# Recovery-variable accumulator (`p_sum`) start moved from ScalarE and GpSimd onto VectorE, with the related semaphore counts renumbered

A Trainium2 kernel in raw Bass, reviewed for correctness before it was run.

## The reference

~~~python
import numpy as np
import jax
import jax.numpy as jnp
def _softmax(x, axis=-1):
    return jax.nn.softmax(x, axis=axis)
def _gelu(x):
    return jax.nn.gelu(x, approximate=True)
def _silu(x):
    return jax.nn.silu(x)
def _sigmoid(x):
    return jax.nn.sigmoid(x)
def _layernorm(x, axis=-1, eps=1e-05):
    m = jnp.mean(x, axis=axis, keepdims=True)
    v = jnp.var(x, axis=axis, keepdims=True)
    return (x - m) / jnp.sqrt(v + eps)
def _scatter_add(tgt, idx, src, axis=0):
    return tgt.at[idx].add(src)
def _segment_sum(src, seg, n):
    return jax.ops.segment_sum(src, seg, n)
kernel_name = 'mk_cond_resid_d2_seqx_r4_178309'
def setup_inputs(seed: int=0):
    np.random.seed(seed)
    _w = jnp.asarray
    def _rec_inputs():
        import jax
        import jax.numpy as jnp
        _rk = jax.random.key(seed)
        x = 8.748e-05 + 1 * jax.random.normal(jax.random.fold_in(_rk, 1), (128, 64, 512), jnp.float32)
        _lenS = 64 - jax.random.randint(jax.random.fold_in(_rk, 7), (128,), 0, max(1, 64 // 4) + 1, jnp.int32)
        _lenS2 = 64 - jax.random.randint(jax.random.fold_in(_rk, 8), (128,), 0, max(1, 64 // 4) + 1, jnp.int32)
        cond_2048 = -9.80646e-05 + 1.00041 * jax.random.normal(jax.random.fold_in(_rk, 11), (128, 512), jnp.float32)
        return (x, cond_2048)
    x, cond_2048 = _rec_inputs()
    def _L0_cond_setup():
        import jax, jax.numpy as jnp
        import numpy as np
        DT = 0.01
        EPSILON = 0.08
        ALPHA = 0.7
        BETA = 0.8
        CLAMP = 20.0
        B, T, N = (64, 128, 512)
        def _derivative(q, p, drive, coupling, bias):
            i_couple = jnp.tanh(q) @ coupling.T
            dq = q - q ** 3 / 3.0 - p + drive + i_couple + bias
            dp = EPSILON * (q + ALPHA - BETA * p)
            return (dq, dp)
        def _rk4_step(q, p, drive, coupling, bias):
            dq1, dp1 = _derivative(q, p, drive, coupling, bias)
            dq2, dp2 = _derivative(q + 0.5 * DT * dq1, p + 0.5 * DT * dp1, drive, coupling, bias)
            dq3, dp3 = _derivative(q + 0.5 * DT * dq2, p + 0.5 * DT * dp2, drive, coupling, bias)
            dq4, dp4 = _derivative(q + DT * dq3, p + DT * dp3, drive, coupling, bias)
            q_next = q + DT / 6.0 * (dq1 + 2 * dq2 + 2 * dq3 + dq4)
            p_next = p + DT / 6.0 * (dp1 + 2 * dp2 + 2 * dp3 + dp4)
            q_next = jnp.clip(q_next, -CLAMP, CLAMP)
            p_next = jnp.clip(p_next, -CLAMP, CLAMP)
            return (q_next, p_next)
        key = jax.random.key(seed)
        k1, k2, k3, k4 = jax.random.split(key, 4)
        return {'q0': jax.random.normal(k1, (B, N), dtype=jnp.float32), 'p0': jax.random.normal(k2, (B, N), dtype=jnp.float32), 'input_drive_seq': jax.random.normal(k3, (B, T, N), dtype=jnp.float32), 'coupling': jax.random.normal(k4, (N, N), dtype=jnp.float32) * 0.01, 'bias': jnp.zeros((N,), dtype=jnp.float32)}
    _L0_cond_all = _L0_cond_setup()
    _L0_cond_in = {k: v for k, v in _L0_cond_all.items() if k in ('coupling', 'bias')}
    del _L0_cond_all
    def _L1_cond_setup():
        import jax, jax.numpy as jnp
        import numpy as np
        HEADS = 16
        EPS = 1e-06
        def _rms_norm(x, g):
            xf = x.astype(jnp.float32)
            y = xf * jax.lax.rsqrt(jnp.mean(xf * xf, axis=-1, keepdims=True) + EPS)
            return y.astype(x.dtype) * g
        key = jax.random.key(seed)
        ks = jax.random.split(key, 6)
        b, n, dim, emb_dim = (4, 512, 512, 512)
        d_head = dim // HEADS
        return {'x': jax.random.normal(ks[0], (b, n, dim), jnp.float32), 'emb': jax.random.normal(ks[1], (b, 1, emb_dim), jnp.float32), 'W_emb': jax.random.normal(ks[2], (emb_dim, 2 * dim), jnp.float32) * emb_dim ** (-0.5), 'b_emb': jnp.zeros((2 * dim,), jnp.float32), 'g_norm': jnp.ones((dim,), jnp.float32), 'W_qkv': jax.random.normal(ks[3], (dim, 3 * dim), jnp.float32) * dim ** (-0.5), 'g_q': jnp.ones((d_head,), jnp.float32), 'g_k': jnp.ones((d_head,), jnp.float32), 'W_out': jax.random.normal(ks[4], (dim, dim), jnp.float32) * dim ** (-0.5)}
    _L1_cond_all = _L1_cond_setup()
    _L1_cond_in = {k: v for k, v in _L1_cond_all.items() if k in ('W_emb', 'b_emb', 'g_norm', 'W_qkv', 'g_q', 'g_k', 'W_out')}
    del _L1_cond_all
    return {'x': x, 'cond_2048': cond_2048, 'L0_cond_coupling': _L0_cond_in['coupling'], 'L0_cond_bias': _L0_cond_in['bias'], 'L1_cond_W_emb': _L1_cond_in['W_emb'], 'L1_cond_b_emb': _L1_cond_in['b_emb'], 'L1_cond_g_norm': _L1_cond_in['g_norm'], 'L1_cond_W_qkv': _L1_cond_in['W_qkv'], 'L1_cond_g_q': _L1_cond_in['g_q'], 'L1_cond_g_k': _L1_cond_in['g_k'], 'L1_cond_W_out': _L1_cond_in['W_out']}
def reference(x, cond_2048, L0_cond_coupling, L0_cond_bias, L1_cond_W_emb, L1_cond_b_emb, L1_cond_g_norm, L1_cond_W_qkv, L1_cond_g_q, L1_cond_g_k, L1_cond_W_out):
    import jax
    import jax.numpy as jnp
    def _L0_cond_ref(q0, p0, input_drive_seq, coupling, bias):
        import jax, jax.numpy as jnp
        import numpy as np
        DT = 0.01
        EPSILON = 0.08
        ALPHA = 0.7
        BETA = 0.8
        CLAMP = 20.0
        B, T, N = (64, 128, 512)
        def _derivative(q, p, drive, coupling, bias):
            i_couple = jnp.tanh(q) @ coupling.T
            dq = q - q ** 3 / 3.0 - p + drive + i_couple + bias
            dp = EPSILON * (q + ALPHA - BETA * p)
            return (dq, dp)
        def _rk4_step(q, p, drive, coupling, bias):
            dq1, dp1 = _derivative(q, p, drive, coupling, bias)
            dq2, dp2 = _derivative(q + 0.5 * DT * dq1, p + 0.5 * DT * dp1, drive, coupling, bias)
            dq3, dp3 = _derivative(q + 0.5 * DT * dq2, p + 0.5 * DT * dp2, drive, coupling, bias)
            dq4, dp4 = _derivative(q + DT * dq3, p + DT * dp3, drive, coupling, bias)
            q_next = q + DT / 6.0 * (dq1 + 2 * dq2 + 2 * dq3 + dq4)
            p_next = p + DT / 6.0 * (dp1 + 2 * dp2 + 2 * dp3 + dp4)
            q_next = jnp.clip(q_next, -CLAMP, CLAMP)
            p_next = jnp.clip(p_next, -CLAMP, CLAMP)
            return (q_next, p_next)
        drive_tbn = jnp.swapaxes(input_drive_seq, 0, 1)
        def scan_fn(carry, drive):
            q, p = carry
            q, p = _rk4_step(q, p, drive, coupling, bias)
            return ((q, p), q)
        (_, _), q_trace_tbn = jax.lax.scan(scan_fn, (q0, p0), drive_tbn)
        return jnp.swapaxes(q_trace_tbn, 0, 1)
    def _L1_cond_ref(x, emb, W_emb, b_emb, g_norm, W_qkv, g_q, g_k, W_out):
        import jax, jax.numpy as jnp
        import numpy as np
        HEADS = 16
        EPS = 1e-06
        def _rms_norm(x, g):
            xf = x.astype(jnp.float32)
            y = xf * jax.lax.rsqrt(jnp.mean(xf * xf, axis=-1, keepdims=True) + EPS)
            return y.astype(x.dtype) * g
        b, n, dim = x.shape
        h = HEADS
        d = dim // h
        scale_shift = emb @ W_emb + b_emb
        scale, shift = jnp.split(scale_shift, 2, axis=-1)
        xn = _rms_norm(x, g_norm) * (1.0 + scale) + shift
        qkv = xn @ W_qkv
        qkv = qkv.reshape(b, n, 3, h, d)
        q, k, v = jnp.moveaxis(qkv, 2, 0)
        q = jnp.swapaxes(q, 1, 2)
        k = jnp.swapaxes(k, 1, 2)
        v = jnp.swapaxes(v, 1, 2)
        q = _rms_norm(q, g_q)
        k = _rms_norm(k, g_k)
        logits = jnp.einsum('bhqd,bhkd->bhqk', q, k) * d ** (-0.5)
        attn = jax.nn.softmax(logits, axis=-1)
        o = jnp.einsum('bhqk,bhkd->bhqd', attn, v)
        o = jnp.swapaxes(o, 1, 2).reshape(b, n, dim)
        return o + o @ W_out
    x = x + _L0_cond_ref(cond_2048, cond_2048, x, L0_cond_coupling, L0_cond_bias)
    x = x + _L1_cond_ref(x, cond_2048[:, None, :], L1_cond_W_emb, L1_cond_b_emb, L1_cond_g_norm, L1_cond_W_qkv, L1_cond_g_q, L1_cond_g_k, L1_cond_W_out)
    return x
_drawn_inputs = setup_inputs
def setup_inputs(seed=0):
    import zlib
    import numpy as np
    out = dict(_drawn_inputs(seed))
    spreads = {'L0_cond_bias': (0.0, 0.1),
     'L1_cond_b_emb': (0.0, 0.1),
     'L1_cond_g_norm': (1.0, 0.2),
     'L1_cond_g_q': (1.0, 0.6),
     'L1_cond_g_k': (1.0, 0.6)}
    factors = {}
    for name, (base, spread) in spreads.items():
        noise = np.random.default_rng([zlib.crc32(name.encode()), seed]).standard_normal(out[name].shape)
        drawn = base * np.exp(spread * noise) if base else spread * noise
        out[name] = jnp.asarray(drawn.astype(out[name].dtype))
    for name, factor in factors.items():
        out[name] = (out[name] * factor).astype(out[name].dtype)
    return out
~~~

## The kernel before

This version passed the check below.

Parts that the change does not touch are left out, as marked.

~~~python
from contextlib import ExitStack
import numpy as np
import concourse.bass as bass
from concourse import mybir
F32 = mybir.dt.float32
F32R = mybir.dt.float32r
I32 = mybir.dt.int32
ALU = mybir.AluOpType
ACT = mybir.ActivationFunctionType
AX = mybir.AxisListType
P = 128
DT, EPSILON, ALPHA, BETA, CLAMP = 0.01, 0.08, 0.7, 0.8, 20.0
HEADS, EPS = 16, 1e-6
STAGES = 4
P_SHIFT = ALPHA / BETA
def rk4_weights():
    q1, q2, q3, q4, p, drive = np.eye(6)
    half = 0.5 * DT
    def dp(q, p_stage):
        return EPSILON * (q - BETA * p_stage)
    p2 = p + half * dp(q1, p)
    p3 = p + half * dp(q2, p2)
    p4 = p + DT * dp(q3, p3)
    p_next = p + DT / 6.0 * (dp(q1, p) + 2 * dp(q2, p2) + 2 * dp(q3, p3) + dp(q4, p4))
    base = [
        q1 + half * (drive - p),
        q1 + half * (drive - p2),
# ... lines 28 to 30 left out
    step = [half, half, DT, DT / 6.0]
    return step, [[float(v) for v in b] for b in base], [float(v) for v in p_next]
def fhn_attention_kernel(nc, x, cond, coupling, bias, w_emb, b_emb, g_norm, w_qkv, g_q, g_k, w_out, out):
    B, T, N = x.shape
    C = N // P
    D = N // HEADS
    HG = P // D
    G = HEADS // HG
    HP = HEADS // 2
    PAIRS = B * T // P
    assert B == P and 2 * T == P and C * P == N and G == C
    A_STEP, BASE, P_NEXT = rk4_weights()
    Q1, Q2, Q3, Q4, PP, DR = range(6)
    NEWTON_STEPS = 3
    ROOT_OPS = 4 + 3 * NEWTON_STEPS
    COMBOS = 9
    x1_scratch = nc.dram_tensor("x1_scratch", (B, T, N), F32, kind="Internal").ap()
    qk_scratch = nc.dram_tensor("qk_scratch", (B, T, 2 * N), F32, kind="Internal").ap()
    v_scratch = nc.dram_tensor("v_scratch", (B, 2, T, N), F32, kind="Internal").ap()
    with ExitStack() as ctx:
        def sb(name, shape, dt=F32):
            return ctx.enter_context(nc.sbuf_tensor(name, shape, dt))
        def sem(name):
            return ctx.enter_context(nc.semaphore(name))
        psum = ctx.enter_context(nc.psum_tensor("psum", [P, 8, 512], F32))
        ps_couple, ps_qT, ps_cube, ps_tanh, ps_xnT = (psum[:, n, :] for n in range(5))
        ps_qkv = [psum[:, 5 + n, :] for n in range(3)]
        ps_QT, ps_KT, ps_O, ps_Y = psum[:, 0, :], psum[:, 1, :], psum[:, 6, :], psum[:, 7, :]
# ... lines 59 to 75 left out
        wout_hi = sb("wout_hi", [P, C, N], F32R)
        wout_lo = sb("wout_lo", [P, C, N], F32R)
        q = [sb(f"q{s + 1}", [P, N]) for s in range(STAGES)]
        p_state = sb("p_state", [P, N])
        p_sum = sb("p_sum", [P, N])
        qraw = sb("qraw", [P, N])
        b_term = sb("b_term", [P, N])
        tanh_hi = sb("tanh_hi", [P, N], F32R)
        tanh_lo = sb("tanh_lo", [P, N], F32R)
        x_in = [sb(f"x_in{k}", [P, N]) for k in range(2)]
        drive = sb("drive", [P, N])
        drive_s = [sb(f"drive_s{n}", [P, N]) for n in range(3)]
        q1_s = [sb(f"q1_s{s}", [P, N]) for s in range(STAGES)]
        base_all = sb("base_all", [P, STAGES * N])
        base = [base_all[:, s * N:(s + 1) * N] for s in range(STAGES)]
        p_s3 = sb("p_s3", [P, N])
        p_s = [base[0], base[1], base[2], p_s3[:, :], p_sum[:, :]]
        x1 = sb("x1", [P, N])
        sq_dump = condT[:, :, :].rearrange("p c n -> p (c n)")
        sumsq = sb("sumsq", [P, 1])
        sumsq_eps = sb("sumsq_eps", [P, 1])
        minus_half = sb("minus_half", [P, 1])
        eps_col = sb("eps_col", [P, 1])
        rms = sb("rms", [P, 1])
        xg = sb("xg", [P, N])
        xn = sb("xn", [P, N])
        xnT_hi = sb("xnT_hi", [P, C, P], F32R)
        xnT_lo = sb("xnT_lo", [P, C, P], F32R)
        head_sum = sb("head_sum", [P, 2 * HEADS])
# ... lines 105 to 117 left out
        PT = base_all[:, 0:2 * N].rearrange("p (h n) -> p h n", h=HP)
# ... lines 119 to 122 left out
        QT = sb("QT", [P, G, P])
# ... lines 124 to 127 left out
        cond_in, couple_in, wqkv_in, wout_in, wemb_in, rows_in, gcols_in = (
            sem(n) for n in ("cond_in", "couple_in", "wqkv_in", "wout_in", "wemb_in", "rows_in", "gcols_in"))
        ident_zero, ident_ready, zeros_ready = sem("ident_zero"), sem("ident_ready"), sem("zeros_ready")
        coupT_ready, coup_hi_ready, coup_split = sem("coupT_ready"), sem("coup_hi_ready"), sem("coup_split")
        condT_done, condT_copied = sem("condT_done"), sem("condT_copied")
        emb_done, emb_read, emb_step = sem("emb_done"), sem("emb_read"), sem("emb_step")
        wqkv_hi_ready, wqkv_split = sem("wqkv_hi_ready"), sem("wqkv_split")
        wout_hi_ready, wout_split = sem("wout_hi_ready"), sem("wout_split")
        bias_ready, gqk_ready, gqk_step = sem("bias_ready"), sem("gqk_ready"), sem("gqk_step")
        q_ready, qT_ready, tanh_hi_ready, tanh_ready, tanh_lo_ready, coupled = (
            sem(n) for n in ("q_ready", "qT_ready", "tanh_hi_ready", "tanh_ready", "tanh_lo_ready", "coupled"))
        sq_ready, cube_ready, b_ready, combos = sem("sq_ready"), sem("cube_ready"), sem("b_ready"), sem("combos")
        drive_ready, drive_s_ready, p_s_ready, q1_s_ready = (
            sem(n) for n in ("drive_ready", "drive_s_ready", "p_s_ready", "q1_s_ready"))
        pd_ready, base_ready, p_sum_ready, qk_copied = sem("pd_ready"), sem("base_ready"), sem("p_sum_ready"), sem("qk_copied")
        x_loaded = [sem(f"x_loaded{k}") for k in range(2)]
        x1_ready, x1_stored, sumsq_ready, rms_ready, xg_ready, xn_ready, xnT_ready = (
            sem(n) for n in ("x1_ready", "x1_stored", "sumsq_ready", "rms_ready", "xg_ready", "xn_ready", "xnT_ready"))
        xnT_hi_ready, xnT_lo_ready, qkv_done = sem("xnT_hi_ready"), sem("xnT_lo_ready"), sem("qkv_done")
        half_ready, sumsq_eps_ready = sem("half_ready"), sem("sumsq_eps_ready")
        v_ready, qk_stored, v_stored = sem("v_ready"), sem("qk_stored"), sem("v_stored")
        qk_loaded, v_loaded, x1_loaded, y_stored = (
            [sem(f"{n}{k}") for k in range(2)] for n in ("qk_loaded", "v_loaded", "x1_loaded", "y_stored"))
        QKT_ready, QT_copied, KT_copied, S_ready, max_ready, shifted_ready, probs_ready = (
            sem(n) for n in ("QKT_ready", "QT_copied", "KT_copied", "S_ready", "max_ready", "shifted_ready", "probs_ready"))
        qk_sq_ready, qk_sum_ready, qk_root, qkn_ready = (
            sem(n) for n in ("qk_sq_ready", "qk_sum_ready", "qk_root", "qkn_ready"))
        sum_ready, rcp_ready, PT_ready, PT_copied, O_ready, o_ready, oT_ready = (
            sem(n) for n in ("sum_ready", "rcp_ready", "PT_ready", "PT_copied", "O_ready", "o_ready", "oT_ready"))
        oT_hi_ready, oT_lo_ready, Y_ready, resid_ready, y_ready = (
            sem(n) for n in ("oT_hi_ready", "oT_lo_ready", "Y_ready", "resid_ready", "y_ready"))
        coupling_nat = stage_w[:, :, 0:N]
        wemb_nat = stage_w[:, :, N:3 * N]
# ... lines 161 to 165 left out
        def _(sp):
# ... lines 167 to 187 left out
            def store_qk(t):
                sp.wait_ge(qk_copied, t + 1)
                sp.dma_start(qk_scratch[:, rows(t), :].rearrange("b o n -> b (o n)"), qk_row[:, :]).then_inc(qk_stored, 16)
            def store_v(t):
# ... lines 192 to 256 left out
        def _(pe):
            def couple(n):
# ... lines 259 to 268 left out
                mm.then_inc(coupled, 1)
            def transpose_q(src, ready, count):
                pe.wait_ge(ready, count)
                for c in range(C):
                    mm = pe.transpose(ps_qT[:, c * P:(c + 1) * P], src[:, c * P:(c + 1) * P], ident[:, :])
                mm.then_inc(qT_ready, 1)
            PRODUCTS = [(a, w, c) for a, w in ((xnT_hi, wqkv_hi), (xnT_hi, wqkv_lo), (xnT_lo, wqkv_hi)) for c in range(C)]
            def project(t, lo, hi):
                for j in range(lo, hi):
                    part, r = divmod(j, len(PRODUCTS))
                    a, w, c = PRODUCTS[r]
                    if j == 0:
                        pe.wait_ge(xnT_lo_ready, t + 1)
                        if not (isinstance(t, int) and t == 0):
                            pe.wait_ge(qk_copied, t)
                    if r == 0 and part == 2 and not (isinstance(t, int) and t == 0):
                        pe.wait_ge(v_ready, t)
# ... lines 286 to 313 left out
            BEFORE, AFTER = (5, 5, 5, 5), (5, 2, 5, 4)
            FIRST = (BEFORE[2] + AFTER[2] + BEFORE[3] + AFTER[3], 36 - BEFORE[1] - AFTER[1], 0, BEFORE[2] + AFTER[2])
            assert FIRST[0] + BEFORE[0] + AFTER[0] == FIRST[1]
            def step(t, ahead, fill_two, fill_one):
                n = t * STAGES
                for s in range(STAGES):
# ... lines 320 to 368 left out
            def attend(i, k, m, first):
                if not first:
                    pe.wait_ge(oT_lo_ready, i)
                pe.wait_ge(PT_copied, i + 1)
# ... lines 373 to 384 left out
            def project_out(i, fresh=False):
                if not fresh:
                    pe.wait_ge(y_ready, i)
                for j, (a, w) in enumerate(((oT_hi, wout_hi), (oT_hi, wout_lo), (oT_lo, wout_hi))):
# ... lines 389 to 392 left out
                    for c in range(C):
                        mm = pe.matmul(ps_Y, a[:, c, :], w[:, c, :], start=(j == 0 and c == 0), stop=(j == 2 and c == C - 1))
                mm.then_inc(Y_ready, 1)
            def pair(i, k, m, first=False, fresh=False, score=True, qk=True):
# ... lines 397 to 399 left out
                if qk:
                    transpose_qk(i + 2)
                if not first:
                    project_out(i - 1, fresh)
                transpose_o(i)
                if score:
                    transpose_probs(i + 1)
            pe.wait_ge(qk_copied, T)
            pe.wait_ge(v_ready, T)
            transpose_qk(0)
# ... lines 410 to 422 left out
        def _(act):
            def square_q(n, src):
                act.wait_ge(q_ready, n + 1)
                act.activation(ps_cube, src, ACT.Square).then_inc(sq_ready, 1)
            def tanh(n):
                act.wait_ge(qT_ready, n + 1)
                act.activation(tanh_hi[:, :], ps_qT, ACT.Tanh).then_inc(tanh_hi_ready, 1)
                act.activation(ps_tanh, ps_qT, ACT.Tanh).then_inc(tanh_ready, 1)
            def scale_drive(t, first=False):
                act.wait_ge(drive_ready, t + 1)
                if not first:
                    act.wait_ge(pd_ready, 4 * t)
                for n, f in enumerate((BASE[0][DR], BASE[2][DR], BASE[3][DR])):
                    o = act.activation(drive_s[n][:, :], drive[:, :], ACT.Copy, scale=f)
                o.then_inc(drive_s_ready, 1)
            def scale_p(t, lo, hi, first=False):
                if lo == 0:
                    act.wait_ge(combos, COMBOS * t - 2 if not first else 1)
                for s in range(lo, hi):
                    if s == 3 and not first:
                        act.wait_ge(pd_ready, 4 * t)
                    w = P_NEXT[PP] if s == STAGES else BASE[s][PP]
                    act.activation(p_s[s], p_state[:, :], ACT.Copy, scale=w).then_inc(p_s_ready, 1)
            def scale_q1(t, lo, hi, first=False):
                if lo == 0 and not first:
                    act.wait_ge(base_ready, 4 * t)
                for s in range(lo, hi):
                    w = (BASE[1][Q1], P_NEXT[Q1], BASE[2][Q1], BASE[3][Q1])[s]
                    act.activation(q1_s[s][:, :], q[0][:, :], ACT.Copy, scale=w).then_inc(q1_s_ready, 1)
            def square_x1(t):
                act.wait_ge(x1_ready, t + 1)
                act.activation(sq_dump, x1[:, :], ACT.Square, accum_out=sumsq[:, :]).then_inc(sumsq_ready, 1)
            def copy_qk(t, first=False):
                act.wait_ge(qkv_done, 3 * t + 2)
                if not first:
                    act.wait_ge(qk_stored, 16 * t)
                act.activation(qk_row[:, :], psum[:, 5:7, :].rearrange("p a n -> p (a n)"), ACT.Copy).then_inc(qk_copied, 1)
            def split_xnT(t):
                act.wait_ge(xnT_ready, t + 1)
                act.activation(xnT_hi[:, :, :].rearrange("p c n -> p (c n)"), ps_xnT, ACT.Copy).then_inc(xnT_hi_ready, 1)
            def copy_v(t, first=False):
                act.wait_ge(qkv_done, 3 * t + 3)
                if not first:
                    act.wait_ge(v_stored, 16 * t)
                else:
                    act.wait_ge(zeros_ready, 1)
                v = ps_qkv[2].rearrange("p (h e d) -> p h e d", e=2, d=D)
                for e in range(2):
                    o = act.activation(v_row[:, e, :].rearrange("p (h e d) -> p h e d", e=2, d=D)[:, :, e, :],
                                       v[:, :, e, :], ACT.Copy)
                o.then_inc(v_ready, 1)
            for c in range(C):
                act.wait_ge(coupT_ready, c + 1)
                act.activation(couple_hi[:, c, :], psum[:, c, :], ACT.Copy).then_inc(coup_hi_ready, 1)
            act.wait_ge(condT_done, 1)
            act.activation(condT[:, :, :].rearrange("p c n -> p (c n)"), psum[:, 4, :], ACT.Copy).then_inc(condT_copied, 1)
            act.wait_ge(coup_split, C)
            scale_p(0, 0, 3, first=True)
            scale_drive(0, first=True)
            def step(t, last, fill_two, fill_one, two_first=False, first=False):
                n = t * STAGES
                tanh(n)
                square_q(n, q[0][:, :])
                scale_q1(t, 0, 1, first)
                scale_p(t, 3, 5, first)
                scale_q1(t, 1, 2, first)
                if fill_one:
                    square_x1(t - 1)
                scale_q1(t, 2, 3)
                square_q(n + 1, q[1][:, :])
                tanh(n + 1)
                scale_q1(t, 3, 4)
                if fill_two:
                    copy_qk(t - 2, two_first)
                square_q(n + 2, q[2][:, :])
                tanh(n + 2)
                if fill_one:
                    split_xnT(t - 1)
                if fill_two:
                    copy_v(t - 2, two_first)
                square_q(n + 3, q[3][:, :])
                tanh(n + 3)
                if not last:
                    scale_p(t + 1, 0, 1)
                    scale_drive(t + 1)
                    scale_p(t + 1, 1, 3)
            step(0, False, False, False, first=True)
            act.wait_ge(wqkv_in, 16)
            for c in range(C):
                for part in range(3):
                    o = act.activation(wqkv_hi[:, c, part * N:(part + 1) * N], wqkv_nat[:, c, part * N:(part + 1) * N], ACT.Copy)
                o.then_inc(wqkv_hi_ready, 1)
            step(1, False, False, True)
            act.wait_ge(wout_in, 16)
            for c in range(C):
                o = act.activation(wout_hi[:, c, :], wout_f32[:, c, :], ACT.Copy)
            o.then_inc(wout_hi_ready, 1)
            step(2, False, True, True, two_first=True)
# ... lines 521 to 532 left out
            def copy_KT(i):
                act.wait_ge(QKT_ready, i + 1)
                for h in range(HG):
                    r = slice(h * D, (h + 1) * D)
                    o = act.activation(KT_diag[r, :, :, h, :], ps_KT[r, :].rearrange("p (g b k) -> p g b k", g=G, b=2), ACT.Copy)
                o.then_inc(KT_copied, 1)
            def scale_QT(i):
                act.activation(QT[:, :, :].rearrange("p g n -> p (g n)"), ps_QT, ACT.Copy, scale=gqk_col[:, 0:1]).then_inc(QT_copied, 1)
            def square_qk(i, k, m, first=False):
                act.wait_ge(qk_loaded[k], 16 * m + 16)
                if not first:
                    act.wait_ge(qk_sum_ready, i)
                act.activation(qk_sq, qk_in[k], ACT.Square).then_inc(qk_sq_ready, 1)
            def exp(i, first=False):
                if not first:
                    act.wait_ge(PT_ready, i)
                    act.wait_ge(sum_ready, i)
# ... lines 550 to 553 left out
            def copy_PT(i):
                act.wait_ge(PT_ready, i + 1)
                act.activation(base_all[:, 0:2 * N], ps_PT, ACT.Copy).then_inc(PT_copied, 1)
            def split_oT(i):
                act.wait_ge(oT_ready, i + 1)
                act.activation(oT_hi[:, :, :].rearrange("p c n -> p (c n)"), ps_O, ACT.Copy).then_inc(oT_hi_ready, 1)
            def pair(i, k, m, score=True, qk=True, square=True):
                if score:
# ... lines 562 to 592 left out
        def _(dve):
            stt = dve.scalar_tensor_tensor
            def cube(n, src):
                dve.wait_ge(sq_ready, n + 1)
                stt(ps_cube, ps_cube, -3.0, src, ALU.add, ALU.mult).then_inc(cube_ready, 1)
            def tanh_split(n):
                dve.wait_ge(tanh_ready, n + 1)
                dve.tensor_tensor(tanh_lo[:, :], ps_tanh, tanh_hi[:, :].bitcast(F32), ALU.subtract).then_inc(tanh_lo_ready, 1)
            def b_of(n, s):
                dve.wait_ge(cube_ready, n + 1)
                stt(b_term[:, :], ps_cube, -A_STEP[s] / 3.0, base[s][:, :], ALU.mult, ALU.add).then_inc(b_ready, 1)
            def combine(dst, src, w, add):
                return stt(dst[:, :], src[:, :], w, add[:, :], ALU.mult, ALU.add)
            def next_q(n, s, dst, done):
                dve.wait_ge(b_ready, n + 1)
                dve.wait_ge(coupled, n + 1)
                stt(dst[:, :], ps_couple, A_STEP[s], b_term[:, :], ALU.mult, ALU.add).then_inc(done, 1)
            def norm_x(t):
                dve.wait_ge(rms_ready, t + 1)
                stt(xg[:, :], x1[:, :], rms[:, 0:1], gs_row[:, :], ALU.mult, ALU.mult).then_inc(xg_ready, 1)
            def split_xnT(t):
                dve.wait_ge(xnT_hi_ready, t + 1)
# ... lines 615 to 617 left out
            dve.wait_ge(cond_in, 16)
            dve.tensor_copy(q[0][:, :], q[1][:, :]).then_inc(q_ready, 1)
            dve.tensor_scalar(p_state[:, :], q[1][:, :], -P_SHIFT, None, ALU.add).then_inc(combos, 1)
            dve.wait_ge(rows_in, 48)
            dve.tensor_scalar(bias_row[:, :], bias_row[:, :], -P_SHIFT, None, ALU.add).then_inc(bias_ready, 1)
            for c in range(C):
                dve.wait_ge(coup_hi_ready, c + 1)
                dve.tensor_tensor(couple_lo[:, c, :], psum[:, c, :], couple_hi[:, c, :].bitcast(F32), ALU.subtract).then_inc(coup_split, 1)
            dve.wait_ge(emb_done, 2)
            dve.tensor_tensor(shift_row[:, :], psum[:, 6, :], emb_bias[:, N:2 * N], ALU.add).then_inc(emb_read, 1)
            dve.tensor_tensor(emb_bias[:, 0:N], psum[:, 5, :], emb_bias[:, 0:N], ALU.add).then_inc(emb_read, 1)
            dve.wait_ge(emb_read, 2)
            stt(gs_row[:, :], emb_bias[:, 0:N], 1.0, gs_row[:, :], ALU.add, ALU.mult).then_inc(emb_step, 1)
            dve.wait_ge(emb_step, 1)
            dve.tensor_scalar(gs_row[:, :], gs_row[:, :], float(np.sqrt(N)), None, ALU.mult).then_inc(emb_step, 1)
            dve.wait_ge(gcols_in, 16 * 2 * HG)
            dve.tensor_tensor(gqk_col[:, :], gq_col[:, :], gk_col[:, :], ALU.mult).then_inc(gqk_step, 1)
            dve.wait_ge(gqk_step, 1)
            dve.tensor_scalar(gqk_col[:, :], gqk_col[:, :], float(D) * float(D) ** -0.5, None, ALU.mult).then_inc(gqk_ready, 1)
            dve.wait_ge(emb_step, 2)
            def step(t, fill_one):
                n = t * STAGES
                c0 = COMBOS * t + 1
                tanh_split(n)
                cube(n, q[0][:, :])
                dve.wait_ge(base_ready, 4 * t + 1)
                b_of(n, 0)
                next_q(n, 0, q[1], q_ready)
                dve.wait_ge(q_ready, n + 2)
                dve.wait_ge(p_sum_ready, t + 1)
                combine(p_sum, q[1], P_NEXT[Q2], p_sum).then_inc(combos, 1)
                cube(n + 1, q[1][:, :])
                tanh_split(n + 1)
                dve.wait_ge(base_ready, 4 * t + 2)
                b_of(n + 1, 1)
                if fill_one:
                    norm_x(t - 1)
                dve.wait_ge(base_ready, 4 * t + 3)
                combine(base[2], q[1], BASE[2][Q2], base[2]).then_inc(combos, 1)
                next_q(n + 1, 1, q[2], q_ready)
                dve.wait_ge(combos, c0 + 1)
                dve.wait_ge(q_ready, n + 3)
                combine(p_sum, q[2], P_NEXT[Q3], p_sum).then_inc(combos, 1)
                cube(n + 2, q[2][:, :])
                tanh_split(n + 2)
                dve.wait_ge(combos, c0 + 2)
                b_of(n + 2, 2)
                if fill_one:
                    split_xnT(t - 1)
                dve.wait_ge(base_ready, 4 * t + 4)
                combine(base[3], q[1], BASE[3][Q2], base[3]).then_inc(combos, 1)
                next_q(n + 2, 2, q[3], q_ready)
                dve.wait_ge(q_ready, n + 4)
                dve.wait_ge(combos, c0 + 3)
                combine(p_sum, q[3], P_NEXT[Q4], p_sum).then_inc(combos, 1)
                cube(n + 3, q[3][:, :])
                dve.wait_ge(combos, c0 + 5)
                dve.wait_ge(p_s_ready, 5 * t + 5)
                dve.tensor_scalar(p_state[:, :], p_sum[:, :], CLAMP - P_SHIFT, -CLAMP - P_SHIFT, ALU.min, ALU.max).then_inc(combos, 1)
                dve.wait_ge(combos, c0 + 4)
                combine(base[3], q[2], BASE[3][Q3], base[3]).then_inc(combos, 1)
                tanh_split(n + 3)
                dve.wait_ge(combos, c0 + 7)
                combine(base[3], q[3], BASE[3][Q4], base[3]).then_inc(combos, 1)
                dve.wait_ge(combos, c0 + 8)
                b_of(n + 3, 3)
                next_q(n + 3, 3, qraw, combos)
                dve.wait_ge(combos, c0 + 9)
                if fill_one:
                    dve.wait_ge(x1_ready, t)
                dve.tensor_scalar(q[0][:, :], qraw[:, :], CLAMP, -CLAMP, ALU.min, ALU.max).then_inc(q_ready, 1)
            step(0, False)
            for c in range(C):
                dve.wait_ge(wqkv_hi_ready, c + 1)
                o = dve.tensor_tensor(wqkv_lo[:, c, :], wqkv_nat[:, c, :], wqkv_hi[:, c, :].bitcast(F32), ALU.subtract)
            o.then_inc(wqkv_split, 1)
            step(1, True)
            dve.wait_ge(wout_hi_ready, 1)
            dve.tensor_tensor(wout_lo[:, :, :], wout_f32[:, :, :], wout_hi[:, :, :].bitcast(F32), ALU.subtract).then_inc(wout_split, 1)
            with dve.Fori(1, T // 2) as m:
# ... lines 698 to 701 left out
            def sum_qk(i):
                dve.wait_ge(qk_sq_ready, i + 1)
                dve.tensor_reduce(head_sum[:, :], qk_sq.rearrange("p (h d) -> p h d", d=D), AX.X, ALU.add).then_inc(qk_sum_ready, 1)
            def head_root(i, lo=0, hi=ROOT_OPS):
                r0 = ROOT_OPS * i
                for j in range(lo, hi):
                    if j == 0:
                        dve.wait_ge(qk_sum_ready, i + 1)
                        o = dve.tensor_scalar(head_eps[:, :], head_sum[:, :], D * EPS, None, ALU.add)
                    elif j == 1:
                        o = dve.tensor_scalar(head_half[:, :], head_sum[:, :], D * EPS, -0.5, ALU.add, ALU.mult)
                    elif j == 2:
                        dve.wait_ge(qk_root, r0 + 1)
                        o = dve.tensor_scalar(head_tmp[:, :].bitcast(I32), head_eps[:, :].bitcast(I32), 1, None,
                                              ALU.logical_shift_right)
                    elif j == 3:
                        dve.wait_ge(qk_root, r0 + 3)
                        if not (isinstance(i, int) and i == 0):
                            dve.wait_ge(qkn_ready, i)
                        o = dve.tensor_scalar(head_rms[:, :].bitcast(I32), head_tmp[:, :].bitcast(I32), -1.0,
                                              float(0x5F3759DF), ALU.mult, ALU.add)
                    else:
                        dve.wait_ge(qk_root, r0 + j)
                        if j % 3 == 1:
                            o = dve.tensor_tensor(head_tmp[:, :], head_rms[:, :], head_rms[:, :], ALU.mult)
                        elif j % 3 == 2:
                            o = dve.tensor_tensor(head_tmp[:, :], head_tmp[:, :], head_half[:, :], ALU.mult)
                        else:
                            o = stt(head_rms[:, :], head_tmp[:, :], 1.5, head_rms[:, :], ALU.add, ALU.mult)
                    o.then_inc(qk_root, 1)
            def shift(i):
                S = ps_S.rearrange("p (h k) -> p h k", k=T)
                halves = [slice(half * HP, (half + 1) * HP) for half in range(2)]
                for n, h in enumerate(halves):
                    dve.wait_ge(S_ready, 2 * i + n + 1)
                    dve.tensor_reduce(neg_max[:, h], S[:, h, :], AX.X, ALU.max, negate=True).then_inc(max_ready, 1)
                for n, h in enumerate(halves):
                    dve.wait_ge(max_ready, 2 * i + n + 1)
                    dve.tensor_tensor(shifted[:, h, :], S[:, h, :], neg_max[:, h].unsqueeze(2).to_broadcast([P, HP, T]),
                                      ALU.add).then_inc(shifted_ready, 1)
            def sum_probs(i):
                dve.wait_ge(probs_ready, 2 * i + 2)
                dve.tensor_reduce(row_sum[:, :], probs[:, :, :], AX.X, ALU.add).then_inc(sum_ready, 1)
            def invert_sum(i):
                dve.wait_ge(sum_ready, i + 1)
                dve.reciprocal(row_rcp[:, :], row_sum[:, :]).then_inc(rcp_ready, 1)
            def norm_o(i, first=False):
                dve.wait_ge(rcp_ready, i + 1)
                dve.wait_ge(O_ready, i + 1)
                if not first:
                    dve.wait_ge(resid_ready, i)
                dve.tensor_tensor(o_row[:, :].rearrange("p (h d) -> p h d", d=D), ps_O.rearrange("p (h d) -> p h d", d=D),
                                  row_rcp[:, :].unsqueeze(2).to_broadcast([P, HEADS, D]), ALU.mult).then_inc(o_ready, 1)
            def split_oT(i):
                dve.wait_ge(oT_hi_ready, i + 1)
# ... lines 757 to 759 left out
            def finish(i, k, m, fresh=False):
                dve.wait_ge(Y_ready, i + 1)
                dve.wait_ge(resid_ready, i + 1)
                if not fresh:
                    dve.wait_ge(y_stored[k], 16 * m)
                dve.tensor_tensor(y_row[k], ps_Y, resid[:, :], ALU.add).then_inc(y_ready, 1)
            def pair(i, k, m, score=True, root=True, fresh=False, first=False):
                if score:
# ... lines 768 to 778 left out
                if root:
                    head_root(i + 3, 4, 9)
                if not first:
                    finish(i - 1, 1 - k, m - 1 + k, fresh)
                if root:
# ... lines 784 to 801 left out
            pair(PAIRS - 2, 0, PAIRS // 2 - 1, root=False)
            pair(PAIRS - 1, 1, PAIRS // 2 - 1, score=False, root=False)
            finish(PAIRS - 1, 1, PAIRS // 2 - 1)
        @block.gpsimd
        def _(pool):
            def add(dst, a, b):
                return pool.tensor_tensor(dst[:, :], a[:, :], b[:, :], ALU.add)
            def add_p(t, s, first=False):
                if s == 0:
                    pool.wait_ge(drive_s_ready, t + 1)
                if s == 3 and not first:
                    pool.wait_ge(b_ready, 4 * t)
                pool.wait_ge(p_s_ready, 5 * t + s + 1)
                pool.tensor_tensor(base[s], drive_s[(0, 0, 1, 2)[s]][:, :], p_s[s], ALU.add).then_inc(pd_ready, 1)
            def add_q1(t, s):
                if s == 0:
                    pool.wait_ge(q_ready, 4 * t + 1)
                    src = q[0]
                else:
                    pool.wait_ge(q1_s_ready, 4 * t + (0, 1, 3, 4)[s])
                    src = q1_s[(0, 0, 2, 3)[s]]
                pool.wait_ge(pd_ready, 4 * t + s + 1)
                add(base[s], base[s], src).then_inc(base_ready, 1)
            def start_p_sum(t):
                pool.wait_ge(p_s_ready, 5 * t + 5)
                pool.wait_ge(q1_s_ready, 4 * t + 2)
                add(p_sum, p_sum, q1_s[1]).then_inc(p_sum_ready, 1)
            def make_drive(t, k, m, first=False):
                pool.wait_ge(x_loaded[k], 16 * m + 16)
                if not first:
                    pool.wait_ge(drive_s_ready, t)
                add(drive, x_in[k], bias_row).then_inc(drive_ready, 1)
            def make_x1(t, k, first=False):
                pool.wait_ge(q_ready, 4 * t + 5)
                if not first:
                    pool.wait_ge(x1_stored, 16 * t)
                add(x1, x_in[k], q[0]).then_inc(x1_ready, 1)
            def rms_x(t, first=False):
                pool.wait_ge(sumsq_ready, t + 1)
                if first:
                    pool.wait_ge(half_ready, 2)
                pool.tensor_tensor(sumsq_eps[:, :], sumsq[:, :], eps_col[:, :], ALU.add).then_inc(sumsq_eps_ready, 1)
                pool.wait_ge(sumsq_eps_ready, t + 1)
                pool.tensor_tensor(rms[:, :], sumsq_eps[:, :], minus_half[:, :], ALU.pow).then_inc(rms_ready, 1)
            def shift_x(t, first=False):
                pool.wait_ge(xg_ready, t + 1)
                if not first:
                    pool.wait_ge(xnT_ready, t)
                add(xn, xg, shift_row).then_inc(xn_ready, 1)
            pool.memset(ident[:, :], 0.0).then_inc(ident_zero, 1)
            pool.wait_ge(ident_zero, 1)
            pool.affine_select(out=ident[:, :], in_=ident[:, :], compare_op=ALU.not_equal, fill=1.0,
                               base=0, pattern=[[-1, P]], channel_multiplier=1).then_inc(ident_ready, 1)
            pool.memset(minus_half[:, :], -0.5).then_inc(half_ready, 1)
            pool.memset(eps_col[:, :], N * EPS).then_inc(half_ready, 1)
            pool.wait_ge(bias_ready, 1)
            make_drive(0, 0, 0, first=True)
            add_p(0, 0)
            add_p(0, 1)
            pool.memset(v_row[:, :, :], 0.0).then_inc(zeros_ready, 1)
            def step(t, k, m, last, fill_one, x_first=False):
                add_q1(t, 0)
                if fill_one:
                    make_x1(t - 1, 1 - k, x_first)
                add_q1(t, 1)
                start_p_sum(t)
                if fill_one:
                    rms_x(t - 1, x_first)
                add_p(t, 2)
                add_q1(t, 2)
                if fill_one:
                    if x_first:
                        pool.wait_ge(emb_read, 2)
                    shift_x(t - 1, x_first)
                add_p(t, 3, first=not fill_one)
                add_q1(t, 3)
                if not last:
                    make_drive(t + 1, 1 - k, m + k)
                    add_p(t + 1, 0)
# ... lines 881 to 893 left out
            def residual(i, k, m, first=False):
                pool.wait_ge(o_ready, i + 1)
                pool.wait_ge(x1_loaded[k], 16 * m + 16)
                if not first:
                    pool.wait_ge(y_ready, i)
                add(resid, o_row, x1_in[k]).then_inc(resid_ready, 1)
            def norm_qk(i, k, first=False):
                pool.wait_ge(qk_root, ROOT_OPS * (i + 1))
                if not first:
                    pool.wait_ge(QKT_ready, i)
                pool.tensor_tensor(qk_norm[:, :].rearrange("p (h d) -> p h d", d=D), qk_in[k].rearrange("p (h d) -> p h d", d=D),
                                   head_rms[:, :].unsqueeze(2).to_broadcast([P, 2 * HEADS, D]), ALU.mult).then_inc(qkn_ready, 1)
            norm_qk(0, 0, first=True)
            norm_qk(1, 1)
# ... lines 908 to 917 left out
_INS = ["x", "cond_2048", "L0_cond_coupling", "L0_cond_bias", "L1_cond_W_emb", "L1_cond_b_emb", "L1_cond_g_norm",
        "L1_cond_W_qkv", "L1_cond_g_q", "L1_cond_g_k", "L1_cond_W_out"]
def kernel(**inputs):
# ... lines 921 to 926 left out
    for name in _INS:
        a = _np.ascontiguousarray(inputs[name])
        arrays[f"in_{name}"] = a
        args.append(nc.dram_tensor(f"in_{name}", a.shape, _mybir.dt.from_np(a.dtype), kind="ExternalInput").ap())
    shape = inputs["x"].shape
    args.append(nc.dram_tensor("out_0", shape, _mybir.dt.float32, kind="ExternalOutput").ap())
# ... lines 933 to 936 left out
~~~

## The change

The RK4 update of the recovery variable accumulates in `p_sum`. Its first two terms, scaled `p_state` and scaled `q[0]`, were made by two ScalarE copies and one GpSimd add. The change computes both on VectorE at the head of each step with a `tensor_scalar` and a fused `combine`, which removes `start_p_sum`, one `q1_s` buffer and the `p_sum_ready` semaphore. The per-step counts of `p_s_ready`, `q1_s_ready` and `combos` are renumbered to match.

~~~diff
--- before.py
+++ after.py
@@ -42,9 +42,9 @@
     A_STEP, BASE, P_NEXT = rk4_weights()
     Q1, Q2, Q3, Q4, PP, DR = range(6)
     NEWTON_STEPS = 3
     ROOT_OPS = 4 + 3 * NEWTON_STEPS
-    COMBOS = 9
+    COMBOS = 10
     x1_scratch = nc.dram_tensor("x1_scratch", (B, T, N), F32, kind="Internal").ap()
     qk_scratch = nc.dram_tensor("qk_scratch", (B, T, 2 * N), F32, kind="Internal").ap()
     v_scratch = nc.dram_tensor("v_scratch", (B, 2, T, N), F32, kind="Internal").ap()
     with ExitStack() as ctx:
@@ -84,13 +84,13 @@
         tanh_lo = sb("tanh_lo", [P, N], F32R)
         x_in = [sb(f"x_in{k}", [P, N]) for k in range(2)]
         drive = sb("drive", [P, N])
         drive_s = [sb(f"drive_s{n}", [P, N]) for n in range(3)]
-        q1_s = [sb(f"q1_s{s}", [P, N]) for s in range(STAGES)]
+        q1_s = [sb(f"q1_s{s}", [P, N]) for s in range(1, STAGES)]
         base_all = sb("base_all", [P, STAGES * N])
         base = [base_all[:, s * N:(s + 1) * N] for s in range(STAGES)]
         p_s3 = sb("p_s3", [P, N])
-        p_s = [base[0], base[1], base[2], p_s3[:, :], p_sum[:, :]]
+        p_s = [base[0], base[1], base[2], p_s3[:, :]]
         x1 = sb("x1", [P, N])
         sq_dump = condT[:, :, :].rearrange("p c n -> p (c n)")
         sumsq = sb("sumsq", [P, 1])
         sumsq_eps = sb("sumsq_eps", [P, 1])
@@ -138,9 +138,9 @@
             sem(n) for n in ("q_ready", "qT_ready", "tanh_hi_ready", "tanh_ready", "tanh_lo_ready", "coupled"))
         sq_ready, cube_ready, b_ready, combos = sem("sq_ready"), sem("cube_ready"), sem("b_ready"), sem("combos")
         drive_ready, drive_s_ready, p_s_ready, q1_s_ready = (
             sem(n) for n in ("drive_ready", "drive_s_ready", "p_s_ready", "q1_s_ready"))
-        pd_ready, base_ready, p_sum_ready, qk_copied = sem("pd_ready"), sem("base_ready"), sem("p_sum_ready"), sem("qk_copied")
+        pd_ready, base_ready, qk_copied = sem("pd_ready"), sem("base_ready"), sem("qk_copied")
         x_loaded = [sem(f"x_loaded{k}") for k in range(2)]
         x1_ready, x1_stored, sumsq_ready, rms_ready, xg_ready, xn_ready, xnT_ready = (
             sem(n) for n in ("x1_ready", "x1_stored", "sumsq_ready", "rms_ready", "xg_ready", "xn_ready", "xnT_ready"))
         xnT_hi_ready, xnT_lo_ready, qkv_done = sem("xnT_hi_ready"), sem("xnT_lo_ready"), sem("qkv_done")
@@ -440,16 +440,14 @@
                     act.wait_ge(combos, COMBOS * t - 2 if not first else 1)
                 for s in range(lo, hi):
                     if s == 3 and not first:
                         act.wait_ge(pd_ready, 4 * t)
-                    w = P_NEXT[PP] if s == STAGES else BASE[s][PP]
-                    act.activation(p_s[s], p_state[:, :], ACT.Copy, scale=w).then_inc(p_s_ready, 1)
+                    act.activation(p_s[s], p_state[:, :], ACT.Copy, scale=BASE[s][PP]).then_inc(p_s_ready, 1)
             def scale_q1(t, lo, hi, first=False):
-                if lo == 0 and not first:
+                if lo == 1 and not first:
                     act.wait_ge(base_ready, 4 * t)
                 for s in range(lo, hi):
-                    w = (BASE[1][Q1], P_NEXT[Q1], BASE[2][Q1], BASE[3][Q1])[s]
-                    act.activation(q1_s[s][:, :], q[0][:, :], ACT.Copy, scale=w).then_inc(q1_s_ready, 1)
+                    act.activation(q1_s[s - 1][:, :], q[0][:, :], ACT.Copy, scale=BASE[s][Q1]).then_inc(q1_s_ready, 1)
             def square_x1(t):
                 act.wait_ge(x1_ready, t + 1)
                 act.activation(sq_dump, x1[:, :], ACT.Square, accum_out=sumsq[:, :]).then_inc(sumsq_ready, 1)
             def copy_qk(t, first=False):
@@ -482,11 +480,10 @@
             def step(t, last, fill_two, fill_one, two_first=False, first=False):
                 n = t * STAGES
                 tanh(n)
                 square_q(n, q[0][:, :])
-                scale_q1(t, 0, 1, first)
-                scale_p(t, 3, 5, first)
                 scale_q1(t, 1, 2, first)
+                scale_p(t, 3, 4, first)
                 if fill_one:
                     square_x1(t - 1)
                 scale_q1(t, 2, 3)
                 square_q(n + 1, q[1][:, :])
@@ -637,15 +634,21 @@
             dve.wait_ge(emb_step, 2)
             def step(t, fill_one):
                 n = t * STAGES
                 c0 = COMBOS * t + 1
+                if fill_one:
+                    dve.wait_ge(combos, c0)
+                dve.tensor_scalar(p_sum[:, :], p_state[:, :], P_NEXT[PP], None, ALU.mult).then_inc(combos, 1)
+                dve.wait_ge(combos, c0 + 1)
+                dve.wait_ge(q_ready, n + 1)
+                combine(p_sum, q[0], P_NEXT[Q1], p_sum).then_inc(combos, 1)
                 tanh_split(n)
                 cube(n, q[0][:, :])
                 dve.wait_ge(base_ready, 4 * t + 1)
                 b_of(n, 0)
                 next_q(n, 0, q[1], q_ready)
                 dve.wait_ge(q_ready, n + 2)
-                dve.wait_ge(p_sum_ready, t + 1)
+                dve.wait_ge(combos, c0 + 2)
                 combine(p_sum, q[1], P_NEXT[Q2], p_sum).then_inc(combos, 1)
                 cube(n + 1, q[1][:, :])
                 tanh_split(n + 1)
                 dve.wait_ge(base_ready, 4 * t + 2)
@@ -654,36 +657,36 @@
                     norm_x(t - 1)
                 dve.wait_ge(base_ready, 4 * t + 3)
                 combine(base[2], q[1], BASE[2][Q2], base[2]).then_inc(combos, 1)
                 next_q(n + 1, 1, q[2], q_ready)
-                dve.wait_ge(combos, c0 + 1)
+                dve.wait_ge(combos, c0 + 2)
                 dve.wait_ge(q_ready, n + 3)
                 combine(p_sum, q[2], P_NEXT[Q3], p_sum).then_inc(combos, 1)
                 cube(n + 2, q[2][:, :])
                 tanh_split(n + 2)
-                dve.wait_ge(combos, c0 + 2)
+                dve.wait_ge(combos, c0 + 3)
                 b_of(n + 2, 2)
                 if fill_one:
                     split_xnT(t - 1)
                 dve.wait_ge(base_ready, 4 * t + 4)
                 combine(base[3], q[1], BASE[3][Q2], base[3]).then_inc(combos, 1)
                 next_q(n + 2, 2, q[3], q_ready)
                 dve.wait_ge(q_ready, n + 4)
-                dve.wait_ge(combos, c0 + 3)
+                dve.wait_ge(combos, c0 + 4)
                 combine(p_sum, q[3], P_NEXT[Q4], p_sum).then_inc(combos, 1)
                 cube(n + 3, q[3][:, :])
+                dve.wait_ge(combos, c0 + 6)
+                dve.wait_ge(p_s_ready, 4 * t + 4)
+                dve.tensor_scalar(p_state[:, :], p_sum[:, :], CLAMP - P_SHIFT, -CLAMP - P_SHIFT, ALU.min, ALU.max).then_inc(combos, 1)
                 dve.wait_ge(combos, c0 + 5)
-                dve.wait_ge(p_s_ready, 5 * t + 5)
-                dve.tensor_scalar(p_state[:, :], p_sum[:, :], CLAMP - P_SHIFT, -CLAMP - P_SHIFT, ALU.min, ALU.max).then_inc(combos, 1)
-                dve.wait_ge(combos, c0 + 4)
                 combine(base[3], q[2], BASE[3][Q3], base[3]).then_inc(combos, 1)
                 tanh_split(n + 3)
-                dve.wait_ge(combos, c0 + 7)
+                dve.wait_ge(combos, c0 + 8)
                 combine(base[3], q[3], BASE[3][Q4], base[3]).then_inc(combos, 1)
-                dve.wait_ge(combos, c0 + 8)
+                dve.wait_ge(combos, c0 + 9)
                 b_of(n + 3, 3)
                 next_q(n + 3, 3, qraw, combos)
-                dve.wait_ge(combos, c0 + 9)
+                dve.wait_ge(combos, c0 + 10)
                 if fill_one:
                     dve.wait_ge(x1_ready, t)
                 dve.tensor_scalar(q[0][:, :], qraw[:, :], CLAMP, -CLAMP, ALU.min, ALU.max).then_inc(q_ready, 1)
             step(0, False)
@@ -810,23 +813,19 @@
                 if s == 0:
                     pool.wait_ge(drive_s_ready, t + 1)
                 if s == 3 and not first:
                     pool.wait_ge(b_ready, 4 * t)
-                pool.wait_ge(p_s_ready, 5 * t + s + 1)
+                pool.wait_ge(p_s_ready, 4 * t + s + 1)
                 pool.tensor_tensor(base[s], drive_s[(0, 0, 1, 2)[s]][:, :], p_s[s], ALU.add).then_inc(pd_ready, 1)
             def add_q1(t, s):
                 if s == 0:
                     pool.wait_ge(q_ready, 4 * t + 1)
                     src = q[0]
                 else:
-                    pool.wait_ge(q1_s_ready, 4 * t + (0, 1, 3, 4)[s])
-                    src = q1_s[(0, 0, 2, 3)[s]]
+                    pool.wait_ge(q1_s_ready, 3 * t + s)
+                    src = q1_s[s - 1]
                 pool.wait_ge(pd_ready, 4 * t + s + 1)
                 add(base[s], base[s], src).then_inc(base_ready, 1)
-            def start_p_sum(t):
-                pool.wait_ge(p_s_ready, 5 * t + 5)
-                pool.wait_ge(q1_s_ready, 4 * t + 2)
-                add(p_sum, p_sum, q1_s[1]).then_inc(p_sum_ready, 1)
             def make_drive(t, k, m, first=False):
                 pool.wait_ge(x_loaded[k], 16 * m + 16)
                 if not first:
                     pool.wait_ge(drive_s_ready, t)
@@ -863,9 +862,8 @@
                 add_q1(t, 0)
                 if fill_one:
                     make_x1(t - 1, 1 - k, x_first)
                 add_q1(t, 1)
-                start_p_sum(t)
                 if fill_one:
                     rms_x(t - 1, x_first)
                 add_p(t, 2)
                 add_q1(t, 2)
~~~

## The check

The check is the build for the chip, then a run in the instruction-level simulator with its race detector on. The run must end, and the outputs must be finite and agree with the reference within bounds. The ways it can end:

A. it passes
B. a data race: two accesses to the same memory (SBUF, PSUM or DRAM) that nothing orders, a PSUM bank conflict among them
C. a semaphore race: a wait that different increments can meet, or an increment or clear that is not ordered with a wait and can change what the wait sees
D. deadlock or hang: instructions wait on each other for ever, whether the build finds the cycle, the simulator stops, or the run times out
E. NaN or inf turns up in an output or on the way
F. wrong values: finite, but they differ from the reference by more than the check allows
G. a read of memory that was never written or still holds another tile's data, or an access out of bounds
H. the build refuses the kernel: no space, an operand or instruction that the hardware rules do not allow, or a check of the builder such as low-precision accumulation
I. the chip stops the program with an error

## The review, before the run

**`combos` (highest risk).** Only VectorE increments it, starting at 1 from the initial `p_state` write. The old step made nine increments, matching `COMBOS = 9`: `p_sum` from q2, `base[2]`, `p_sum` from q3, `base[3]`, `p_sum` from q4, `p_state`, `base[3]`, `base[3]`, `qraw`.

The change adds two increments, the new `tensor_scalar` and the new `combine(p_sum, q[0], P_NEXT[Q1], p_sum)`. It removes none, because the deleted GpSimd add used `p_sum_ready`. A step therefore makes 11 increments, while `COMBOS = 10` and the later waits move up by only one.

At t = 0, with `c0 = 1`, the values after each operation are:
- `tensor_scalar` 2, `q[0]` term 3, `q[1]` term 4
- `base[2]` 5
- `q[2]` term 6
- `base[3]` first 7
- `q[3]` term 8
- `p_state` 9
- `base[3]` second 10, third 11
- `qraw` 12

**`p_state`, VectorE to ScalarE.** ScalarE's `scale_p(1, 0, 1)` runs `act.wait_ge(combos, COMBOS * t - 2 ...)`, which is 8. That value is reached by the `q[3]` term of `p_sum`. The clip that writes `p_state` is number 9.

No other wait covers this read. `tanh(n + 3)` and `square_q(n + 3)` order ScalarE only after `q[3]`, which VectorE writes before `p_state`. So ScalarE reads `p_state` unordered with VectorE's write. The gap grows by one per step: at t = 3 ScalarE waits for 38, and the write is number 42.

**VectorE read-after-write at t = 0:**
- `p_state` reads `p_sum` after waiting for `c0 + 6` = 7, but the last `p_sum` write is 8. Only `cube` lies between, and its wait does not cover that write.
- The third `base[3]` combine waits for 9, but the second is 10.
- `b_of(n + 3, 3)` waits for 10, but the `base[3]` write just before it is 11.
- The clip of `q[0]` waits for `c0 + 10` = 11, but the `qraw` write is 12. It reads directly behind the writer.

The Trainium skill's VectorE performance page says that the drain between operations does not make a same-engine read-after-write safe. The old waits named exactly these producers.

The waits before the `q[2]` and `q[3]` terms, before `b_of(n + 2, 2)` and before the second `base[3]` combine are one short as well. There the waits on `q_ready`, raised by a later VectorE instruction, probably cover the gap.

**New head of the step.** `dve.wait_ge(combos, c0 + 1)` and the `c0 + 2` wait before the `q[1]` term are right for t = 0. Step 0 skips the wait for the initial `p_state`, but many VectorE operations with completed waits lie between. From t = 4, `c0` = 41 falls short of the previous `p_state` write, number 42.

**`p_s_ready`.** Three increments come ahead of the step and one (s = 3) inside it, so four per step. `4 * t + s + 1` in `add_p` and `4 * t + 4` before the clip agree. Safe.

**`q1_s_ready`.** Three per step, in the order s = 1, 2, 3; `3 * t + s` and `q1_s[s - 1]` agree. Reuse is guarded by `base_ready` at `4 * t`, now under `lo == 1`, which is the first call. Safe.

**`p_sum` ownership.** ScalarE and GpSimd no longer touch it. Only VectorE order matters.

**Deadlock.** Every `combos` wait is at or below the value really reached, and the other counts match. No wait is out of reach.

**Numerics and memory.** The weights are the same: `P_NEXT[PP]`, `P_NEXT[Q1]` and `BASE[s][Q1]`. Shapes and dtypes are unchanged, and `p_sum` is written before it is read. Executed in program order the values could come out right, since two `tanh` activations delay ScalarE's read. The race detector judges the missing order, however.

**Semaphore race.** All `combos` increments come from one in-order engine, so no competing increments meet a wait. The fault is in the data that the wait should protect.

**Least trusted place:** `COMBOS = 10` against eleven increments, above all the `p_state` wait in `scale_p`.

A 3%, B 91%, C 2%, D 1%, E 0.5%, F 2%, G 0.2%, H 0.2%, I 0.1%

Forecast: B

## The result

The version failed with a data race.

~~~text
RaceCondition: Single-core race (core 0)
READ(p_sum) without proper synchronization with prior op WRITE(p_sum) which is DVE instruction #32, but this READ is only synchronized with DVE instructions through #31.
Prior Instruction I-2234 : DVE TensorScalarPtr wait:S[combos]>=5 out=[dt.float32@p_sum_set:[[512, 128], [1, 512]]] in=[dt.float32@q4_set:[[512, 128], [1, 512]], 0.00013333333333333334, dt.float32@p_sum_set:[[512, 128], [1, 512]]] op0=AluOpType.mult reverse0=False op1=AluOpType.add reverse1=False apply_transpose=False is_tensor_scalar_addr=False is_scalar_tensor_tensor=True is_tensor_tensor_scan=False negate_second_output=False  update:S[combos]++1
Current Instruction I-2239 : DVE TensorScalarPtr wait:S[p_s_ready]>=4 out=[dt.float32@p_state_set:[[512, 128], [1, 512]]] in=[dt.float32@p_sum_set:[[512, 128], [1, 512]], 19.125, -20.875] op0=AluOpType.min reverse0=False op1=AluOpType.max reverse1=False apply_transpose=False is_tensor_scalar_addr=False is_scalar_tensor_tensor=False is_tensor_tensor_scan=False negate_second_output=False  update:S[combos]++1
~~~

## The repair

A later version passed the same check. Against the failing version:

~~~diff
--- before.py
+++ after.py
@@ -37,19 +37,19 @@
     HG = P // D
     G = HEADS // HG
     HP = HEADS // 2
     PAIRS = B * T // P
     assert B == P and 2 * T == P and C * P == N and G == C
     A_STEP, BASE, P_NEXT = rk4_weights()
     Q1, Q2, Q3, Q4, PP, DR = range(6)
     NEWTON_STEPS = 3
     ROOT_OPS = 4 + 3 * NEWTON_STEPS
-    COMBOS = 10
+    COMBOS = 11
     x1_scratch = nc.dram_tensor("x1_scratch", (B, T, N), F32, kind="Internal").ap()
     qk_scratch = nc.dram_tensor("qk_scratch", (B, T, 2 * N), F32, kind="Internal").ap()
     v_scratch = nc.dram_tensor("v_scratch", (B, 2, T, N), F32, kind="Internal").ap()
     with ExitStack() as ctx:
         def sb(name, shape, dt=F32):
             return ctx.enter_context(nc.sbuf_tensor(name, shape, dt))
         def sem(name):
             return ctx.enter_context(nc.semaphore(name))
         psum = ctx.enter_context(nc.psum_tensor("psum", [P, 8, 512], F32))
@@ -652,46 +652,46 @@
                 cube(n + 1, q[1][:, :])
                 tanh_split(n + 1)
                 dve.wait_ge(base_ready, 4 * t + 2)
                 b_of(n + 1, 1)
                 if fill_one:
                     norm_x(t - 1)
                 dve.wait_ge(base_ready, 4 * t + 3)
                 combine(base[2], q[1], BASE[2][Q2], base[2]).then_inc(combos, 1)
                 next_q(n + 1, 1, q[2], q_ready)
-                dve.wait_ge(combos, c0 + 2)
+                dve.wait_ge(combos, c0 + 3)
                 dve.wait_ge(q_ready, n + 3)
                 combine(p_sum, q[2], P_NEXT[Q3], p_sum).then_inc(combos, 1)
                 cube(n + 2, q[2][:, :])
                 tanh_split(n + 2)
-                dve.wait_ge(combos, c0 + 3)
+                dve.wait_ge(combos, c0 + 4)
                 b_of(n + 2, 2)
                 if fill_one:
                     split_xnT(t - 1)
                 dve.wait_ge(base_ready, 4 * t + 4)
                 combine(base[3], q[1], BASE[3][Q2], base[3]).then_inc(combos, 1)
                 next_q(n + 2, 2, q[3], q_ready)
                 dve.wait_ge(q_ready, n + 4)
-                dve.wait_ge(combos, c0 + 4)
+                dve.wait_ge(combos, c0 + 5)
                 combine(p_sum, q[3], P_NEXT[Q4], p_sum).then_inc(combos, 1)
                 cube(n + 3, q[3][:, :])
-                dve.wait_ge(combos, c0 + 6)
+                dve.wait_ge(combos, c0 + 7)
                 dve.wait_ge(p_s_ready, 4 * t + 4)
                 dve.tensor_scalar(p_state[:, :], p_sum[:, :], CLAMP - P_SHIFT, -CLAMP - P_SHIFT, ALU.min, ALU.max).then_inc(combos, 1)
-                dve.wait_ge(combos, c0 + 5)
+                dve.wait_ge(combos, c0 + 6)
                 combine(base[3], q[2], BASE[3][Q3], base[3]).then_inc(combos, 1)
                 tanh_split(n + 3)
-                dve.wait_ge(combos, c0 + 8)
+                dve.wait_ge(combos, c0 + 9)
                 combine(base[3], q[3], BASE[3][Q4], base[3]).then_inc(combos, 1)
-                dve.wait_ge(combos, c0 + 9)
+                dve.wait_ge(combos, c0 + 10)
                 b_of(n + 3, 3)
                 next_q(n + 3, 3, qraw, combos)
-                dve.wait_ge(combos, c0 + 10)
+                dve.wait_ge(combos, c0 + 11)
                 if fill_one:
                     dve.wait_ge(x1_ready, t)
                 dve.tensor_scalar(q[0][:, :], qraw[:, :], CLAMP, -CLAMP, ALU.min, ALU.max).then_inc(q_ready, 1)
             step(0, False)
             for c in range(C):
                 dve.wait_ge(wqkv_hi_ready, c + 1)
                 o = dve.tensor_tensor(wqkv_lo[:, c, :], wqkv_nat[:, c, :], wqkv_hi[:, c, :].bitcast(F32), ALU.subtract)
             o.then_inc(wqkv_split, 1)
             step(1, True)
~~~

## Which parts matter

Each of these was run through the same check:

- the repair without its part at lines 661 to 661 (from `dve.wait_ge(combos, c0 + 2)`) of the failing version: passed the check
- the repair without its part at lines 666 to 666 (from `dve.wait_ge(combos, c0 + 3)`) of the failing version: passed the check
- only the part of the repair at lines 674 to 688 (from `dve.wait_ge(combos, c0 + 4)`) of the failing version: failed with a data race ("RaceCondition: Single-core race (core 0) / WRITE(p_state) without proper synchronization with prior op READ(p_state) which is Activation instruction #28, but this WRITE is only synchronized with Activation instructions through #25. / Prior Instruction I-1559 : ACT Activation wait:S[combos]>=8 out=[dt.float32@base_all_set:[[2048, 128], [1, 512]]] in=[dt.float32@p_state_set:[[512, 128], [1, 512]], 0, -0.005, 0] func=ActivationFunctionType.Copy  update:S[p_s_ready]++1")
- the repair without its part at lines 46 to 46 (from `COMBOS = 10`) of the failing version: failed with a data race ("RaceCondition: Single-core race (core 0) / WRITE(p_state) without proper synchronization with prior op READ(p_state) which is Activation instruction #28, but this WRITE is only synchronized with Activation instructions through #25. / Prior Instruction I-1559 : ACT Activation wait:S[combos]>=8 out=[dt.float32@base_all_set:[[2048, 128], [1, 512]]] in=[dt.float32@p_state_set:[[512, 128], [1, 512]], 0, -0.005, 0] func=ActivationFunctionType.Copy  update:S[p_s_ready]++1")
- only the part of the repair at lines 46 to 46 (from `COMBOS = 10`) of the failing version: failed with a data race, as before
- only the part of the repair at lines 661 to 661 (from `dve.wait_ge(combos, c0 + 2)`) of the failing version: failed with a data race, as before

## Why

**The fault.** The step now makes eleven increments of `combos`, but the change counts ten. Two were added: the `tensor_scalar` into `p_sum` and `combine(p_sum, q[0], P_NEXT[Q1], p_sum)`. None was removed, because the deleted GpSimd add raised `p_sum_ready`. `COMBOS = 10` and most of the later waits moved by one, where two were needed.

**The message.** The prior instruction waits for `S[combos]>=5`, reads `q4_set` and scales by 0.0001333, which is DT/6 times EPSILON. It is the q[3] term of `p_sum`, behind `c0 + 4` with `c0 = 1`, so it belongs to step 0.

In step 0 the counts reached are:
- 1: initial `p_state`
- 2: `tensor_scalar`
- 3: q[0] term
- 4: q[1] term
- 5: `base[2]`
- 6: q[2] term
- 7: first `base[3]` combine
- 8: q[3] term

The clip that writes `p_state` reads `p_sum` behind `dve.wait_ge(combos, c0 + 6)`, which is 7. That covers the first `base[3]` combine and not the q[3] term.

Counting the printed VectorE operations from `tensor_copy(q[0]...)`, the q[3] term is #32 and `next_q(n + 2, 2, q[3], q_ready)` is #31. The wait on `q_ready`, `n + 4`, covers #31. This agrees with "only synchronized with DVE instructions through #31".

**A second race from the same miscount.** `scale_p(1, 0, 1)` waits for `COMBOS * t - 2`, which is 8, while the clip of `p_state` is increment 9. The runs that left `COMBOS` at 10 and corrected lines 674 to 688 fail here. The reader waits for `S[combos]>=8` and scales by -0.005. Counted from the printed ScalarE code it is #28, and #25 is `square_q(n + 3, ...)`, the last ScalarE work that `cube(n + 3)` waits for. The shortfall grows by one per step.

**What removes it.** Two parts of the repair are needed, the first by a run of the repair without it, the second by the code and by the run of `COMBOS = 11` alone.
- `COMBOS = 11` makes the ScalarE wait 9 and gives every later step the right `c0`. Without it the `p_state` race remains.
- Lines 674 to 688 raise the waits from the q[3] term to the clip of `q[0]`. `COMBOS = 11` alone fails as before, since `c0` is 1 at t = 0 whatever `COMBOS` is. `c0 + 7` is the line that answers the printed message.

This is a cure: each wait again names the count its producer reaches.

**What is not needed.** The repair passes without the change at line 661, and also without the one at line 666. `q_ready` at `n + 3` is raised by a VectorE instruction that follows both the q[1] term and the `base[2]` combine, so it already orders those reads. Line 661 alone fails as before. The renumbering of `p_s_ready` and `q1_s_ready` has no part in the failure, and the repair leaves it alone.

**Not settled.** Leaving out lines 661 and 666 together was not run, nor was the whole repair without lines 674 to 688. The lines inside 674 to 688 were not run singly. There, `c0 + 5` before the q[3] term and `c0 + 6` before the second `base[3]` combine look covered by `q_ready` at `n + 4`.

## On a chip

Probably harmful, though perhaps not at the pair the tool reports: the Trainium skill's VectorE page says the drain does not make a same-engine read-after-write safe, but measured that one intervening operation removes the stale read, and `cube` lies between that pair. By the code, `b_of(n + 3, 3)` and the clip of `q[0]` read directly behind their writers with waits that are too low, and ScalarE can read `p_state` before VectorE's clip writes it, which would feed a stale state into the next step. No chip run is shown.

## The review in hindsight

The review was right, and the deciding step was listing the increments of one step: "A step therefore makes 11 increments, while `COMBOS = 10` and the later waits move up by only one." It also named the exact pair the tool reported: "`p_state` reads `p_sum` after waiting for `c0 + 6` = 7, but the last `p_sum` write is 8."

It ranked the ScalarE read of `p_state` first. That race is real and appears in the two runs that left `COMBOS` at 10 and corrected lines 674 to 688, but the VectorE read of `p_sum` was reported first.

One real flaw is the remark that "the values could come out right, since two `tanh` activations delay ScalarE's read". In those two runs the tool lists ScalarE's read as the prior operation and the write of `p_state` as the later one. The delay therefore cannot be relied on there.

Its "probably cover" for the low waits behind `q_ready` is supported by the runs without lines 661 and 666, each taken alone. The other two such waits were not tested singly.

## What to carry to other kernels

When operations that increment a shared counting semaphore are added, list every increment of one trip with its number. Compare that total with the stride constant and each wait with its producer's number. A wrong stride leaves the first trip's in-trip offsets untouched and can also reach waits on other engines, so check both: here neither correction passed without the other. A wait that is too low does not itself hang, and one may be harmless when the reader also waits for another semaphore that a later instruction of the same compute engine raises, so look for that cover before judging each line.
